# Moving the row-maximum stores from the ScalarE DMA queue to the SP queue, with the SP loads spread across the attention steps

A Trainium2 kernel in raw Bass, reviewed for correctness before it was run.

## The reference

~~~python
import numpy as np
import jax
import jax.numpy as jnp
def _softmax(x, axis=-1):
    return jax.nn.softmax(x, axis=axis)
def _gelu(x):
    return jax.nn.gelu(x, approximate=True)
def _silu(x):
    return jax.nn.silu(x)
def _sigmoid(x):
    return jax.nn.sigmoid(x)
def _layernorm(x, axis=-1, eps=1e-05):
    m = jnp.mean(x, axis=axis, keepdims=True)
    v = jnp.var(x, axis=axis, keepdims=True)
    return (x - m) / jnp.sqrt(v + eps)
def _scatter_add(tgt, idx, src, axis=0):
    return tgt.at[idx].add(src)
def _segment_sum(src, seg, n):
    return jax.ops.segment_sum(src, seg, n)
kernel_name = 'mk_flamingo_gated_d1_seqx_r8_4a3878'
def setup_inputs(seed: int=0):
    np.random.seed(seed)
    _w = jnp.asarray
    def _rec_inputs():
        import jax
        import jax.numpy as jnp
        _rk = jax.random.key(seed)
        x = -0.0002928 + 1 * jax.random.normal(jax.random.fold_in(_rk, 1), (16, 128, 128), jnp.float32)
        _lenS = 128 - jax.random.randint(jax.random.fold_in(_rk, 7), (16,), 0, max(1, 128 // 4) + 1, jnp.int32)
        _lenS2 = 128 - jax.random.randint(jax.random.fold_in(_rk, 8), (16,), 0, max(1, 128 // 4) + 1, jnp.int32)
        _ctx_1024P = jax.random.normal(jax.random.fold_in(_rk, 11), (16, 16, 128), jnp.float32)
        _ctx_1024c = jax.random.dirichlet(jax.random.fold_in(_rk, 511), 0.3 * jnp.ones((16,), jnp.float32), (16, 128))
        _ctx_1024t = jnp.einsum('bsk,bkd->bsd', _ctx_1024c, _ctx_1024P)
        _ctx_1024t = _ctx_1024t * jax.lax.rsqrt(jnp.mean(jnp.square(_ctx_1024t)) + 1e-12) * 0.953939
        ctx_1024 = -1.39393e-06 + 0.999914 * (_ctx_1024t + 0.3 * jax.random.normal(jax.random.fold_in(_rk, 611), (16, 128, 128), jnp.float32))
        _g = jax.random.normal(jax.random.fold_in(_rk, 9001), (2, 1), jnp.float32)
        _g = jnp.sign(_g) * jnp.maximum(jnp.abs(_g), 1.0) + (_g == 0) * 1.0
        g_xattn = _g[0]
        g_ffn = _g[1]
        return (x, ctx_1024, g_xattn, g_ffn)
    x, ctx_1024, g_xattn, g_ffn = _rec_inputs()
    def _L0_xattn_setup():
        import jax, jax.numpy as jnp
        import numpy as np
        D = 128
        H = 16
        HD = D // H
        SCALE = float(np.sqrt(HD))
        key = jax.random.key(seed)
        ks = jax.random.split(key, 12)
        B, T = (2, 256)
        std = 1.0 / np.sqrt(D)
        return {'query': jax.random.normal(ks[0], (B, T, D), jnp.float32), 'key_': jax.random.normal(ks[1], (B, T, D), jnp.float32), 'value': jax.random.normal(ks[2], (B, T, D), jnp.float32), 'Wq': jax.random.normal(ks[3], (D, D), jnp.float32) * std, 'bq': jax.random.normal(ks[4], (D,), jnp.float32) * std, 'Wk': jax.random.normal(ks[5], (D, D), jnp.float32) * std, 'bk': jax.random.normal(ks[6], (D,), jnp.float32) * std, 'Wv': jax.random.normal(ks[7], (D, D), jnp.float32) * std, 'bv': jax.random.normal(ks[8], (D,), jnp.float32) * std, 'Wo': jax.random.normal(ks[9], (D, D), jnp.float32) * std, 'bo': jax.random.normal(ks[10], (D,), jnp.float32) * std}
    _L0_xattn_all = _L0_xattn_setup()
    _L0_xattn_in = {k: v for k, v in _L0_xattn_all.items() if k in ('Wq', 'bq', 'Wk', 'bk', 'Wv', 'bv', 'Wo', 'bo')}
    del _L0_xattn_all
    def _L0_ffn_setup():
        import jax, jax.numpy as jnp
        import numpy as np
        B, S, D, E, K = (4, 256, 128, 8, 2)
        H = 4 * D
        key = jax.random.key(seed)
        ks = jax.random.split(key, 4)
        sc = lambda n: 1.0 / np.sqrt(n)
        return {'x': jax.random.normal(ks[0], (B, S, D), jnp.float32), 'gate_w': jax.random.normal(ks[1], (D, E), jnp.float32) * sc(D), 'gate_b': jnp.zeros((E,), jnp.float32), 'w1': jax.random.normal(ks[2], (E, D, H), jnp.float32) * sc(D), 'b1': jnp.zeros((E, H), jnp.float32), 'w2': jax.random.normal(ks[3], (E, H, D), jnp.float32) * sc(H), 'b2': jnp.zeros((E, D), jnp.float32)}
    _L0_ffn_all = _L0_ffn_setup()
    _L0_ffn_in = {k: v for k, v in _L0_ffn_all.items() if k in ('gate_w', 'gate_b', 'w1', 'b1', 'w2', 'b2')}
    del _L0_ffn_all
    return {'x': x, 'ctx_1024': ctx_1024, 'g_xattn': g_xattn, 'g_ffn': g_ffn, 'L0_xattn_Wq': _L0_xattn_in['Wq'], 'L0_xattn_bq': _L0_xattn_in['bq'], 'L0_xattn_Wk': _L0_xattn_in['Wk'], 'L0_xattn_bk': _L0_xattn_in['bk'], 'L0_xattn_Wv': _L0_xattn_in['Wv'], 'L0_xattn_bv': _L0_xattn_in['bv'], 'L0_xattn_Wo': _L0_xattn_in['Wo'], 'L0_xattn_bo': _L0_xattn_in['bo'], 'L0_ffn_gate_w': _L0_ffn_in['gate_w'], 'L0_ffn_gate_b': _L0_ffn_in['gate_b'], 'L0_ffn_w1': _L0_ffn_in['w1'], 'L0_ffn_b1': _L0_ffn_in['b1'], 'L0_ffn_w2': _L0_ffn_in['w2'], 'L0_ffn_b2': _L0_ffn_in['b2']}
def reference(x, ctx_1024, g_xattn, g_ffn, L0_xattn_Wq, L0_xattn_bq, L0_xattn_Wk, L0_xattn_bk, L0_xattn_Wv, L0_xattn_bv, L0_xattn_Wo, L0_xattn_bo, L0_ffn_gate_w, L0_ffn_gate_b, L0_ffn_w1, L0_ffn_b1, L0_ffn_w2, L0_ffn_b2):
    import jax
    import jax.numpy as jnp
    def _L0_xattn_ref(query, key_, value, Wq, bq, Wk, bk, Wv, bv, Wo, bo):
        import jax, jax.numpy as jnp
        import numpy as np
        D = 128
        H = 16
        HD = D // H
        SCALE = float(np.sqrt(HD))
        B, Tq, _ = query.shape
        Q = (query @ Wq.T + bq).reshape(B, Tq, H, HD).transpose(0, 2, 1, 3)
        K = (key_ @ Wk.T + bk).reshape(B, -1, H, HD).transpose(0, 2, 1, 3)
        V = (value @ Wv.T + bv).reshape(B, -1, H, HD).transpose(0, 2, 1, 3)
        scores = jnp.einsum('bhqd,bhkd->bhqk', Q, K) / SCALE
        attn = jax.nn.softmax(scores, axis=-1)
        ctx = jnp.einsum('bhqk,bhkd->bhqd', attn, V)
        ctx = ctx.transpose(0, 2, 1, 3).reshape(B, Tq, D)
        return ctx @ Wo.T + bo
    def _L0_ffn_ref(x, gate_w, gate_b, w1, b1, w2, b2):
        import jax, jax.numpy as jnp
        import numpy as np
        B, S, D, E, K = (4, 256, 128, 8, 2)
        H = 4 * D
        Bx, Sx, Dx = x.shape
        n_exp = w1.shape[0]
        logits = jnp.einsum('bsd,de->bse', x, gate_w) + gate_b
        scores = jax.nn.softmax(logits, axis=-1)
        topk_s, topk_i = jax.lax.top_k(scores, K)
        onehot = jax.nn.one_hot(topk_i, n_exp, dtype=scores.dtype)
        dispatch = jnp.einsum('bske,bsk->bse', onehot, topk_s)
        xf = x.reshape(-1, Dx)
        wf = dispatch.reshape(-1, n_exp)
        out = jnp.zeros_like(xf)
        for i in range(n_exp):
            wi = wf[:, i:i + 1]
            h = jax.nn.relu(xf * wi @ w1[i] + b1[i])
            y = h @ w2[i] + b2[i]
            out = jnp.where(wi > 0, y, out)
        return out.reshape(Bx, Sx, Dx)
    x = x + jnp.tanh(g_xattn[0]) * _L0_xattn_ref(_layernorm(x, axis=-1), ctx_1024, ctx_1024, L0_xattn_Wq, L0_xattn_bq, L0_xattn_Wk, L0_xattn_bk, L0_xattn_Wv, L0_xattn_bv, L0_xattn_Wo, L0_xattn_bo)
    x = x + jnp.tanh(g_ffn[0]) * _L0_ffn_ref(_layernorm(x, axis=-1), L0_ffn_gate_w, L0_ffn_gate_b, L0_ffn_w1, L0_ffn_b1, L0_ffn_w2, L0_ffn_b2)
    return x
_drawn_inputs = setup_inputs
def setup_inputs(seed=0):
    import zlib
    import numpy as np
    out = dict(_drawn_inputs(seed))
    spreads = {'L0_ffn_gate_b': (0.0, 0.1), 'L0_ffn_b1': (0.0, 0.1), 'L0_ffn_b2': (0.0, 0.1)}
    factors = {}
    for name, (base, spread) in spreads.items():
        noise = np.random.default_rng([zlib.crc32(name.encode()), seed]).standard_normal(out[name].shape)
        drawn = base * np.exp(spread * noise) if base else spread * noise
        out[name] = jnp.asarray(drawn.astype(out[name].dtype))
    for name, factor in factors.items():
        out[name] = (out[name] * factor).astype(out[name].dtype)
    return out
~~~

## The kernel before

This version passed the check below.

Parts that the change does not touch are left out, as marked.

~~~python
import numpy as np
import concourse.bass as bass
from concourse import mybir
from contextlib import ExitStack
SEQS, QLEN, D = 16, 128, 128
HEADS, HD = 16, 8
EXPERTS, HID = 8, 512
TOKENS = SEQS * QLEN
P = 128
CHUNK = 4
CT = CHUNK * QLEN
CHUNKS = SEQS // CHUNK
PAIRS = HEADS // 2
TERMS = 6
SLOTS = 8
HALVES = 2
ROWS = 64
RING = 2
NPART = 3
VW = HD + 1
VZ = 2 * VW
HC = HID // P
CAP = TOKENS + P
TILES = TOKENS // P + EXPERTS - 1
XW = D + EXPERTS
RW = 144
SCALE_AT, SHIFT_AT, TOKEN_AT = XW, XW + 1, XW + 2
WROW = HID + HC * D + HC
WARM = 10
EPS = 1e-5
GROUP = CHUNK
GROUPS = SEQS // GROUP
EARLY = -(-((SEQS - GROUP) * QLEN - EXPERTS * (P - 1)) // P)
LATE = TILES - EARLY
FIRST_PACK = (("wk", D), ("bk", 1), ("wq", D), ("bq", 1), ("ident", P), ("bv", 1))
VALUE_PACK = (("wv", D),)
LATE_PACK = (("wo", D), ("wog", EXPERTS), ("gate_w", EXPERTS), ("centre", P), ("wo_rows", D), ("bo_col", 1),
             ("expert_no", EXPERTS), ("region", EXPERTS), ("upto", EXPERTS * EXPERTS), ("tiles_no", TILES),
             ("token_no", SEQS), ("row_no", 1), ("spare", RW))
HALF_PACK = (("identb", P), ("before", P))
ROW_PACK = (("bo", D), ("bog", EXPERTS), ("gate_b", EXPERTS), ("gates", 2))
TERM_PARTS = {"q": (0, 1, 2, 0, 1, 0), "k": (0, 0, 0, 1, 1, 2)}
def build(nc, io):
    fp32, bf16 = mybir.dt.float32, mybir.dt.bfloat16
    i32, u32 = mybir.dt.int32, mybir.dt.uint32
    ALU, ACT, AX = mybir.AluOpType, mybir.ActivationFunctionType, mybir.AxisListType
    ds = bass.ds
    rows_dram = nc.dram_tensor("rows_dram", [EXPERTS * CAP + P, RW], fp32, kind="Internal").ap()
    with ExitStack() as ctx:
        def sb(name, shape, dt=fp32):
            return ctx.enter_context(nc.sbuf_tensor(name, shape, dt))
        def sem(name):
            return ctx.enter_context(nc.semaphore(name))
# ... lines 54 to 64 left out
        wox = field("late", LATE_PACK, "wo", XW)
        (_, wog, gate_w, centre, wo_rows, bo_col, expert_no, region, upto, tiles_no, token_no, row_no, spare) = (
            field("late", LATE_PACK, n) for n, _ in LATE_PACK)
        upto = upto.rearrange("p (e f) -> p e f", e=EXPERTS)
# ... lines 69 to 74 left out
        gwc = sb("gwc", [P, EXPERTS])
        b2g = sb("b2g", [P, EXPERTS, D])
        x = sb("x", [P, SEQS, XW])
        routed = sb("routed", [P, SEQS, RW])
        ctxT = sb("ctxT", [P, TOKENS])
        stats = sb("stats", [P, SEQS, 6])
# ... lines 81 to 88 left out
        part = {n: [sb(f"{n}_part{u}", [P, NPART, CT], bf16) for u in range(RING)] for n in "kq"}
        stack = {n: sb(f"{n}_stack", [P, CHUNKS, PAIRS, CT], bf16) for n in "qk"}
        qst, kst = stack["q"], stack["k"]
        vall = sb("vall", [P, SEQS, PAIRS, 2 * VZ])
        smax = [sb(f"smax{u}", [P, 2, PAIRS]) for u in range(2)]
        nmax = [sb(f"nmax{u}", [P, 2, 2, PAIRS], bf16) for u in range(2)]
        nmaxT = [sb(f"nmaxT{u}", [4 * PAIRS, P], bf16) for u in range(2)]
        probs = [sb(f"probs{u}", [P, HALVES, 2, CHUNK, P]) for u in range(2)]
        oT = [sb(f"oT{u}", [P, HALVES, P]) for u in range(2)]
# ... lines 98 to 119 left out
        R, LOADS = 6, 12
# ... lines 121 to 123 left out
        def take(n, place_):
            used[place_] += n
            assert used[place_] <= spaces[place_].shape[-1]
            return spaces[place_][:, used[place_] - n:used[place_]]
        wexp = sb("wexp", [P, EXPERTS, WROW])
        w1cur = [take(HID + HC, "q") for u in range(R)]
        rows = [take(RW, "q") for t in range(TILES)]
        scaled = [take(D, "q") for u in range(R)]
        rowsT = [take(P, "q") for u in range(R)]
        hidT = [take(HC * P, "k").rearrange("p (c t) -> p c t", c=HC) for u in range(R)]
        result = [take(D, "k") for t in range(TILES)]
        pairs = [ctx.enter_context(nc.psum_tensor(f"pair{i}", [P, 2 * CT], fp32)) for i in range(3)]
        act_bank, dve_bank = (ctx.enter_context(nc.psum_tensor(f"bank{i}", [P, CT], fp32)) for i in (6, 7))
# ... lines 137 to 144 left out
        ranks = dve_bank[:, 424:424 + (GROUP + 1) * EXPERTS].rearrange("p (t e) -> p t e", e=EXPERTS)
        s_first, s_wv, s_row, s_half, s_late, s_b2 = (
            sem(f"{n}_loaded") for n in ("first_pack", "value_pack", "row_pack", "half_pack", "late_pack", "b2_rows"))
        s_xin = [sem(f"x_{c}_loaded") for c in range(CHUNKS)]
        s_cin = [sem(f"ctx_{c}_loaded") for c in range(CHUNKS)]
        s_slots = [sem(f"other_slots_{c}_filled") for c in range(CHUNKS)]
        s_clear = {n: sem(f"{n}_stack_cleared") for n in "kq"}
        s_ones, s_vzero, s_azero = sem("ones_ready"), sem("v_columns_ready"), sem("act_bank_cleared")
        s_gates, s_spare = sem("gates_ready"), sem("spare_stored")
        s_veps, s_rstd, s_shift1 = sem("variance_plus_eps_ready"), sem("rstd_ready"), sem("row_shift_and_std_ready")
        s_xn = {e: sem(f"xn_ready_by_{e}") for e in ("act", "dve", "pool")}
        s_xt, s_xtc = sem("xn_transposed"), sem("xnT_ready")
        s_proj, s_high, s_rest, s_mid, s_low = (
            {n: sem(f"{n}_{what}") for n in "kq"} for what in ("projected", "high_ready", "rest_ready", "middle_ready", "low_ready"))
        s_stack = {n: [sem(f"{n}_stack_{c}_filled") for c in range(CHUNKS)] for n in "kq"}
        s_v, s_vc = sem("v_projected"), sem("v_ready")
        s_gwp, s_gwc, s_gox, s_wog = (sem(n) for n in ("gate_centred", "gwc_ready", "gate_products_ready", "wog_ready"))
        s_xgp, s_xg, s_xb = sem("x_gate_products_ready"), sem("x_gate_ready"), sem("x_plus_bias_ready")
        s_pool, s_chain = sem("pool_own_order"), sem("dve_own_order")
        s_s1, s_mx, s_nm, s_mt, s_mtc = (sem(n) for n in (
            "score_halves_ready", "maxima_halves_taken", "max_split", "max_transposed", "max_copied"))
        s_mrow = [sem(f"max_rows_stored_{u}") for u in range(4)]
        s_s2, s_exp, s_pv, s_ot, s_ott = (sem(n) for n in (
            "shifted_halves_ready", "probs_halves_ready", "pv_done", "pv_evacuated", "pv_transposed"))
# ... lines 169 to 179 left out
        s_out = sem("results_stored")
        s_wexp, s_b2g, s_w1 = sem("expert_weights_loaded"), sem("b2_gated"), sem("w1_in_place")
        s_z, s_tt, s_ttc, s_up, s_ra, s_rv, s_down, s_xb2, s_res = (sem(n) for n in (
            "rows_scaled", "rows_transposed", "rowsT_ready", "hidden_ready", "relu_by_act", "relu_by_dve",
# ... lines 184 to 196 left out
        def tok(u):
            return slice(u * QLEN, (u + 1) * QLEN)
        def seq_of(n):
            return n // CHUNK, tok(n % CHUNK)
        ALL_STACK = 16 * TERMS
        LAG_MT, LAG_S2, LAG_PV, LAG_HT = 1, 3, 4, 5
        STEPS = SEQS + LAG_HT
        FRONT_K, FRONT_Q, FRONT_G = {2: 2, 6: 3}, {3: 2, 7: 3}, {4: 2, 8: 3}
        CHOOSE, WEIGH, PLACE = {10: 0, 14: 1}, {11: 0, 15: 1}, {11: 0, 15: 1, 19: 2}
        def items(n):
            return [n - lag if 0 <= n - lag < SEQS else None for lag in (0, LAG_MT, LAG_S2, LAG_PV, LAG_HT)]
        def pair_uses():
            for n in range(STEPS):
                q, _, s, _, _ = items(n)
                for t in range(HALVES):
                    if s is not None:
                        yield "shifted", s, t
                    if q is not None:
                        yield "score", q, t
                if n in FRONT_K:
# ... lines 217 to 224 left out
                return bank[{"k": (0, 3), "q": (2, 5)}[n][c]]
            return bank[2 * home[n, c, 0]]
        def turned_bank(c):
            return bank[(1, 4)[c]] if c < 2 else bank[2 * home["k", c, 0] + 1]
        def value_bank(c):
            return bank[(6, 7)[c]] if c < 2 else bank[2 * home["q", c, 0] + 1]
        def group(g):
            return slice(g * GROUP, (g + 1) * GROUP)
        def out_place(t):
            if t < EARLY - 1:
                return bank[6][:, t * D:(t + 1) * D]
            return bank[5 + (t - EARLY + 1) % 2][:, 0:D]
        block = ctx.enter_context(nc.Block())
        @block.sync
        def _(sp):
            def load_x(c):
                sp.dma_start(x[:, chunk(c), 0:D], io["x"][:, chunk(c), :]).then_inc(s_xin[c], 16)
            def load_ctx(c):
                sp.dma_start(ctxT[:, c * CT:(c + 1) * CT], io["ctxT"][:, c * CT:(c + 1) * CT]).then_inc(s_cin[c], 16)
            def slots(c):
                zeros = io["zeros"].to_broadcast([2 * HD, PAIRS * CT])
                for n, slot, source in (("k", 6, io["minus"]), ("k", 7, zeros), ("q", 6, zeros), ("q", 7, zeros)):
                    sp.dma_start(stack[n][slot:P:SLOTS, c].rearrange("r g t -> r (g t)"), source).then_inc(s_slots[c], 16)
            def fill(n, c, k):
                if k == 0:
                    sp.wait_ge(s_high[n], c + 1)
                elif k == 1 and c == 0:
                    sp.wait_ge(s_mid[n], 1)
                else:
                    sp.wait_ge(s_low[n], c + 1)
                for s in range(TERMS):
                    if TERM_PARTS[n][s] == k:
                        sp.dma_start(stack[n][s:P:SLOTS, c], part[n][c % RING][:, k, :]).then_inc(s_stack[n][c], 16)
            def fill_lower(n, c):
                fill(n, c, 1)
                fill(n, c, 2)
            load_x(0)
            load_x(1)
            load_ctx(1)
            for c in range(2, CHUNKS):
                load_x(c)
                load_ctx(c)
            sp.wait_ge(s_clear["k"], 1)
            sp.dma_start(kst[6:P:32, 0].rearrange("r g t -> r (g t)"), io["minus"][0:2 * HD:4, :]).then_inc(s_slots[0], 16)
            sp.wait_ge(s_clear["q"], 1)
            for c in range(CHUNKS):
                for n in "kq":
                    fill(n, c, 0)
                    fill_lower(n, c)
                if c + 1 < CHUNKS:
                    slots(c + 1)
            sp.dma_start(b2g[:, :, :].rearrange("p e d -> p (e d)"), io["b2"].to_broadcast([P, EXPERTS * D])).then_inc(s_b2, 16)
            sp.wait_ge(s_late, 16)
            fronts = rows_dram[0:EXPERTS * CAP, :].rearrange("(e r) w -> r e w", r=CAP)[0:P]
            sp.dma_start(fronts, spare.unsqueeze(1).to_broadcast([P, EXPERTS, RW])).then_inc(s_spare, 16)
            sp.dma_start(rows_dram[EXPERTS * CAP:EXPERTS * CAP + P, :], spare).then_inc(s_spare, 16)
            for e in range(EXPERTS):
                sp.dma_start(wexp[:, e, :], io["wexp"][e * P:(e + 1) * P, :]).then_inc(s_wexp, 16)
            def load_tile(t):
                first = sp.value_load(tab[0:1, TILES + t:TILES + t + 1], min_val=0, max_val=EXPERTS * CAP)
                wait(sp, s_z, t - LOADS + 1)
                sp.dma_start(rows[t], rows_dram[ds(first, P), :]).then_inc(s_tile[t % LOADS], 16)
            sp.wait_ge(s_taba, 1)
            sp.wait_ge(s_scat, 16 * (SEQS - GROUP))
            for t in range(EARLY):
                load_tile(t)
            sp.wait_ge(s_tabb, 1)
            sp.wait_ge(s_spare, 32)
            sp.wait_ge(s_scat_last, 16 * GROUP)
            for t in range(EARLY, TILES):
                load_tile(t)
            sp.wait_ge(s_out, 16 * TILES)
        @block.gpsimd
        def _(pool):
            order = Order(pool, s_pool)
            G = nc.gpsimd
            order.after(G.memset(power[:, :], -0.5))
            G.memset(kst[:, 0].rearrange("p g t -> p (g t)").bitcast(fp32), 0.0).then_inc(s_clear["k"], 1)
            G.memset(vall[:, :, :, VW:VZ + VW], 0.0)
            G.memset(vall[:, :, :, VZ + VW + HD:2 * VZ], 1.0)
            G.memset(vall[:, :, :, HD:VW], 1.0).then_inc(s_vzero, 1)
            def powers(c):
                pool.wait_ge(s_veps, c + 1)
                G.tensor_tensor(rstd[:, chunk(c)], veps[:, chunk(c)], power[:, chunk(c)], ALU.pow).then_inc(s_rstd, 1)
                pool.wait_ge(s_rstd, c + 1)
                order.after(G.tensor_tensor(shift[:, chunk(c)], mv[:, chunk(c), 0], rstd[:, chunk(c)], ALU.mult))
                order.after(G.tensor_scalar(shift[:, chunk(c)], shift[:, chunk(c)], -1.0, 0.0, ALU.mult, ALU.add))
                G.tensor_tensor(std[:, chunk(c)], veps[:, chunk(c)], rstd[:, chunk(c)], ALU.mult).then_inc(s_shift1, 1)
            def normalise(c):
                wait(pool, s_xt, c - RING + 1)
                for b in range(CHUNK):
                    at = c * CHUNK + b
                    ins = G.tensor_scalar(xn[c % RING][:, b, :], x[:, at, 0:D], rstd[:, at:at + 1], shift[:, at:at + 1],
                                          ALU.mult, ALU.add)
                ins.then_inc(s_xn["pool"], 1)
            def lower_parts(n, c):
                pool.wait_ge(s_rest[n], c + 1)
                if c >= RING:
                    pool.wait_ge(s_stack[n][c - RING], ALL_STACK)
                order.after(G.tensor_copy(part[n][c % RING][:, 1, :], rest[n][c % RING][:, :]))
                G.tensor_tensor(part[n][c % RING][:, 2, :], rest[n][c % RING][:, :], part[n][c % RING][:, 1, :], ALU.subtract)\
                 .then_inc(s_low[n], 1)
            def add_bias(c):
                if c == 0:
                    pool.wait_ge(s_gates, 1)
                    pool.wait_ge(s_wog, 1)
                    order.after(G.tensor_tensor(box, box, gates[:, 0:1].to_broadcast([P, XW]), ALU.mult))
                pool.wait_ge(s_xg, c + 1)
                G.tensor_tensor(x[:, chunk(c), :], x[:, chunk(c), :], box.unsqueeze(1).to_broadcast([P, CHUNK, XW]), ALU.add)\
                 .then_inc(s_xb, 1)
            def powers2(g):
                pool.wait_ge(s_veps2, g + 1)
                G.tensor_tensor(rstd2[:, group(g)], veps2[:, group(g)], power[:, group(g)], ALU.pow).then_inc(s_rstd2, 1)
            def scatter(seqs):
                for t in seqs:
                    pool.wait_ge(s_routed, t // GROUP + 1)
                    pool.indirect_dma_start(rows_dram, bass.IndirectOffsetOnAxis(ap=rowpos[:, t:t + 1], axis=0),
                                            routed[:, t, :], None).then_inc(s_scat if t < SEQS - GROUP else s_scat_last, 16)
            def split_max(n):
# ... lines 344 to 348 left out
            def gate_b2():
                pool.wait_ge(s_b2, 16)
                G.tensor_scalar(b2g[:, :, :].rearrange("p e d -> p (e d)"), b2g[:, :, :].rearrange("p e d -> p (e d)"),
                                gates[:, 1:2], 0.0, ALU.mult, ALU.add).then_inc(s_b2g, 1)
            powers(0)
# ... lines 354 to 403 left out
            for t in range(TILES):
# ... lines 405 to 407 left out
                pool.wait_ge(s_res, t + 1)
                pool.indirect_dma_start(io["out"], bass.IndirectOffsetOnAxis(ap=token[:, t:t + 1].bitcast(u32), axis=0), result[t], None,
                                        bounds_check=TOKENS - 1, oob_is_err=False).then_inc(s_out, 16)
        @block.scalar
        def _(act):
            A = nc.scalar.activation
            act.dma_start(packs["first"][:, :], io["first"]).then_inc(s_first, 16)
            act.dma_start(ctxT[:, 0:CT], io["ctxT"][:, 0:CT]).then_inc(s_cin[0], 16)
            act.wait_ge(s_ones, 1)
            A(junk[:, :], onesb[:, 0:1], ACT.Exp)
            act.dma_start(packs["value"][:, :], io["value"]).then_inc(s_wv, 16)
            act.dma_start(packs["late"][:, :], io["late"]).then_inc(s_late, 16)
            act.dma_start(packs["row"][:, :], io["row"].to_broadcast([P, packs["row"].shape[1]])).then_inc(s_row, 16)
            act.dma_start(packs["half"][:, :], io["half"]).then_inc(s_half, 16)
            act.wait_ge(s_first, 16)
            def high(n, c):
# ... lines 424 to 426 left out
                A(part[n][c % RING][:, 0, :], front_bank(n, c), ACT.Identity, bias=bk if n == "k" else bq)\
                    .then_inc(s_high[n], 1)
            def middle(n):
                act.wait_ge(s_rest[n], 1)
                A(part[n][0][:, 1, :], rest[n][0][:, :], ACT.Copy).then_inc(s_mid[n], 1)
            def turn_out(c):
                act.wait_ge(s_xt, c + 1)
                wait(act, s_xg, c - RING + 1)
                A(xnT[c % RING][:, :], turned_bank(c), ACT.Copy).then_inc(s_xtc, 1)
            def values(c):
                act.wait_ge(s_v, c + 1)
                for r in range(2):
                    at = r * (VZ + VW)
                    ins = A(vall[:, chunk(c), :, at:at + HD].rearrange("p b j d -> p (b j) d"),
                            value_bank(c).rearrange("p (m r d) -> p m r d", r=2, d=HD)[:, :, r, :], ACT.Copy)
                ins.then_inc(s_vc, 1)
            high("k", 0)
            act.wait_ge(s_shift1, 1)
            act.wait_ge(s_xin[0], 16)
            A(xn[0][:, 3, :], x[:, 3, 0:D], ACT.Identity, bias=shift[:, 3:4], scale=rstd[:, 3:4]).then_inc(s_xn["act"], 1)
            middle("k")
            turn_out(0)
            high("q", 0)
            middle("q")
            high("k", 1)
            act.wait_ge(s_vzero, 1)
            values(0)
            act.wait_ge(s_row, 16)
            A(gates[:, :], gate_in, ACT.Tanh).then_inc(s_gates, 1)
            turn_out(1)
            high("q", 1)
            values(1)
            act.wait_ge(s_late, 16)
            act.wait_ge(s_vc, 1)
            A(act_bank[:, :].rearrange("p (k d) -> p k d", d=P), spare[:, 0:P].unsqueeze(1).to_broadcast([P, CHUNK, P]), ACT.Copy)\
                .then_inc(s_azero, 1)
            def exponent(s, t):
                if t == 0:
                    wait(act, s_pv, s - 1)
                act.wait_ge(s_s2, HALVES * s + t + 1)
                A(probs[s % 2][:, t].rearrange("p h g q -> p (h g q)"), pairs[home["shifted", s, t]][:, :], ACT.Exp,
                  scale=HD ** -0.5).then_inc(s_exp, 1)
            def gate_exp(g):
                act.wait_ge(s_shift, g + 1)
                A(escore[:, group(g), :], shifted[:, group(g), :], ACT.Exp).then_inc(s_gexp, 1)
            def store_max(m):
                wait(act, s_mrow[m % 4], 16 * (m // 4))
                if m >= 2:
                    act.wait_ge(s_mrow[(m - 2) % 4], 16 * ((m - 2) // 4 + 1))
                A(nmaxT[m % 2][:, :], max_turned, ACT.Copy).then_inc(s_mtc, 1)
                c, u = seq_of(m)
                act.wait_ge(s_mtc, m + 1)
                act.dma_start(qst[6:P:32, c, :, u], nmaxT[m % 2][:, :]).then_inc(s_mrow[m % 4], 16)
            for n in range(STEPS):
                q, m, s, v, h = items(n)
                if s is not None:
                    exponent(s, 0)
                if s is not None and n >= SEQS:
                    exponent(s, 1)
                if v is not None:
                    act.wait_ge(s_pv, v + 1)
                if m is not None:
                    act.wait_ge(s_mt, m + 1)
                if h is not None:
                    act.wait_ge(s_ht, h + 1)
                if m is not None:
                    store_max(m)
                if v is not None:
                    wait(act, s_ott, v - 1)
                    A(oT[v % 2][:, :, :], pv_out, ACT.Copy).then_inc(s_ot, 1)
                if h is not None:
                    wait(act, s_wo, h)
                    A(headsT[:, :], heads_turned, ACT.Identity, bias=bv).then_inc(s_htc, 1)
                if s is not None and n < SEQS:
                    exponent(s, 1)
                if n in FRONT_K:
                    high("k", FRONT_K[n])
                    turn_out(FRONT_K[n])
                if n in FRONT_Q:
                    high("q", FRONT_Q[n])
                    values(FRONT_Q[n])
                if n in CHOOSE:
                    gate_exp(CHOOSE[n])
                if n == 18:
                    gate_exp(2)
            def copy_w1(t):
                e = act.value_load(tab[0:1, t:t + 1], min_val=0, max_val=EXPERTS - 1)
                A(w1cur[t % R], wexp[:, ds(e, 1), HC * D:WROW].rearrange("p a w -> p (a w)"), ACT.Copy).then_inc(s_w1, 1)
            def scale_rows(t):
                act.wait_ge(s_tile[t % LOADS], 16 * (t // LOADS + 1))
                wait(act, s_tt, t - R + 1)
                A(scaled[t % R], rows[t][:, 0:D], ACT.Identity, bias=rows[t][:, SHIFT_AT:SHIFT_AT + 1],
                  scale=rows[t][:, SCALE_AT:SCALE_AT + 1]).then_inc(s_z, 1)
            def turn_rows(t):
                act.wait_ge(s_tt, t + 1)
                wait(act, s_up, t - R + 1)
                A(rowsT[t % R], bank[0][:, 0:P], ACT.Copy).then_inc(s_ttc, 1)
            def relu(t):
                act.wait_ge(s_up, t + 1)
                wait(act, s_down, t - R + 1)
                for c in range(HC if t < EARLY else HC - 1):
                    ins = A(hidT[t % R][:, c, :], bank[1 + t % 2][:, c * P:(c + 1) * P], ACT.Relu,
                            bias=w1cur[t % R][:, HID + c:HID + c + 1])
                ins.then_inc(s_ra, 1)
            act.wait_ge(s_taba, 1)
            act.wait_ge(s_wexp, 16 * EXPERTS)
            for t in range(EARLY):
                copy_w1(t)
                if t == 1:
                    gate_exp(GROUPS - 1)
            for first, last in ((0, EARLY), (EARLY, TILES)):
                scale_rows(first)
                for t in range(first, last + 1):
                    if t + 1 < last:
                        scale_rows(t + 1)
                    if t < last:
                        turn_rows(t)
                    if t > first:
                        relu(t - 1)
        @block.vector
        def _(dve):
            order = Order(dve, s_chain)
            V = nc.vector
            V.memset(onesb[:, :], 1.0).then_inc(s_ones, 1)
            V.memset(qst[:, 0].rearrange("p g t -> p (g t)").bitcast(fp32), 0.0).then_inc(s_clear["q"], 1)
            for g in range(GROUPS):
                V.memset(chosenb[g][:, GROUP, :], 0.0)
            V.memset(done[:, EXPERTS:EXPERTS + 1], 0.0)
            V.memset(again[:, 0:EARLY], 0)
            V.memset(limit[:, EXPERTS:EXPERTS + 1], float(EXPERTS * CAP + P))
            V.memset(routed[:, :, SCALE_AT:RW], 0.0)
            def first_stats(c):
                dve.wait_ge(s_xin[c], 16)
# ... lines 560 to 574 left out
            def x_gate(c, where):
                V.tensor_tensor(x[:, chunk(c), D:XW], where.rearrange("p (t e) -> p t e", e=EXPERTS),
                                std[:, chunk(c)].unsqueeze(2).to_broadcast([P, CHUNK, EXPERTS]), ALU.mult).then_inc(s_xg, 1)
            first_stats(0)
            dve.wait_ge(s_rstd, 1)
# ... lines 580 to 590 left out
            first_stats(2)
            dve.wait_ge(s_late, 16)
            V.tensor_copy(routed[:, :, TOKEN_AT].bitcast(i32), token_no.bitcast(i32))
            first_stats(3)
# ... lines 595 to 620 left out
            GE = [P, GROUP, EXPERTS]
            def wide(a):
                return a.unsqueeze(2).to_broadcast(GE)
            def all_rows(a):
                return a.unsqueeze(1).to_broadcast(GE)
            def choose(g):
                of = group(g)
# ... lines 628 to 632 left out
                order.after(ins)
                V.tensor_tensor(shifted[:, of, :], top[:, of, :], top[:, of, 0:1].to_broadcast(GE), ALU.subtract)\
                 .then_inc(s_shift, 1)
                for t in range(g * GROUP, (g + 1) * GROUP):
# ... lines 637 to 670 left out
            def past_ends(tiles, of_each):
                shape = [P, tiles, EXPERTS]
                order.after(V.tensor_tensor(tab8[:, :, :], upto, of_each.unsqueeze(1).to_broadcast(E88), ALU.mult))
                order.after(V.reduce_sum(ends[:, :], tab8[:, :, :], axis=AX.X))
                order.after(V.tensor_tensor(past[:, 0:tiles, :], ends[:, :].unsqueeze(1).to_broadcast(shape),
                                            tiles_no[:, 0:tiles].unsqueeze(2).to_broadcast(shape), ALU.is_le))
                order.after(V.reduce_sum(tile_e[:, 0:tiles], past[:, 0:tiles, :], axis=AX.X))
                if tiles == LATE:
                    V.tensor_tensor(past_limit[:, :, :], past[:, :, :], limit_step[:, :].unsqueeze(1).to_broadcast(shape), ALU.mult)
                order.after(V.tensor_tensor(past[:, 0:tiles, :], past[:, 0:tiles, :],
                                            adjust[:, :].unsqueeze(1).to_broadcast(shape), ALU.mult))
                order.after(V.reduce_sum(tile_r[:, 0:tiles], past[:, 0:tiles, :], axis=AX.X))
            def early_counts():
# ... lines 684 to 686 left out
                order.after(V.tensor_copy(full[:, :], count_i[:, :]))
                order.after(V.tensor_scalar(adjust[:, :], full[:, :], -float(P), float(CAP), ALU.mult, ALU.add))
            def early_table():
                past_ends(EARLY, full[:, :])
# ... lines 691 to 699 left out
            def late_table():
# ... lines 701 to 707 left out
                order.after(V.tensor_tensor(adjust[:, :], behind[:, :], left[:, :], ALU.subtract))
                order.after(V.tensor_scalar(adjust[:, :], adjust[:, :], float(P), float(CAP), ALU.mult, ALU.add))
                past_ends(LATE, left[:, :])
                order.after(V.tensor_scalar(tile_at[:, :], tiles_no[:, 0:LATE], float(P), first_at[:, 0:1], ALU.mult, ALU.add))
# ... lines 712 to 718 left out
            def weighted_heads(v):
# ... lines 720 to 722 left out
                V.tensor_tensor(heads_out[:, :, :, :], turned[:, :, :, 0:HD],
                                rsum[:, :, :].unsqueeze(3).to_broadcast([P, PAIRS, 2, HD]), ALU.mult).then_inc(s_norm, 1)
            def add_x(h):
                dve.wait_ge(s_xb, h // CHUNK + 1)
                V.scalar_tensor_tensor(out=routed[:, h, 0:XW], in0=projected, scalar=gates[:, 0:1], in1=x[:, h, :],
                                       op0=ALU.mult, op1=ALU.add).then_inc(s_x1, 1)
            for n in range(STEPS):
                q, m, s, v, h = items(n)
                if q is not None:
                    maxima(q, 0)
                if n in CHOOSE:
# ... lines 734 to 736 left out
                if 0 <= n - LAG_HT - 1 < SEQS:
                    moments(n - LAG_HT - 1)
                if q is not None:
                    maxima(q, 1)
                if 0 <= n - LAG_HT - 1 < SEQS:
# ... lines 742 to 746 left out
                if n in FRONT_Q:
                    take_rest("q", FRONT_Q[n])
                if v is not None:
                    dve.wait_ge(s_ott, v + 1)
                if h is not None:
                    dve.wait_ge(s_wo, h + 1)
                if n in FRONT_G:
                    dve.wait_ge(s_xgp, FRONT_G[n] - 1)
                if n in PLACE:
                    dve.wait_ge(s_rank, PLACE[n] + 1)
                if v is not None:
                    weighted_heads(v)
                if h is not None:
                    add_x(h)
                if n in FRONT_G:
# ... lines 762 to 782 left out
            def copy_w1(t, e):
                wait(dve, s_up, t - R + 1)
                wait(dve, s_ra, t - R + 1)
                V.tensor_copy(w1cur[t % R], wexp[:, ds(e, 1), HC * D:WROW].rearrange("p a w -> p (a w)")).then_inc(s_w1, 1)
            def add_b2(t, e):
                dve.wait_ge(s_tile[t % LOADS], 16 * (t // LOADS + 1))
                V.tensor_tensor(result[t], rows[t][:, 0:D], b2g[:, ds(e, 1), :].rearrange("p a d -> p (a d)"), ALU.add)\
                 .then_inc(s_xb2, 1)
            def relu(t):
# ... lines 792 to 822 left out
        def _(pe):
            M, T = nc.tensor.matmul, nc.tensor.transpose
# ... lines 825 to 843 left out
            def keep_warm(times):
                for k in range(times):
                    M(bank[7], onesb[:, :], onesb[:, 0:1].to_broadcast([P, CT]), start=True, stop=True)
            pe.wait_ge(s_ones, 1)
            keep_warm(WARM)
# ... lines 849 to 855 left out
            project_q(0)
            pe.wait_ge(s_late, 16)
            M(bank[1][:, 0:EXPERTS], centre, gate_w, start=True, stop=True).then_inc(s_gwp, 1)
            project_k(1)
# ... lines 860 to 862 left out
            M(bank[1][:, 8:16], wo_rows, gwc[:, :], start=True, stop=True)
            M(bank[1][:, 16:24], bo_col.to_broadcast([P, P]), gwc[:, :], start=True, stop=True)
            gate_of_x(0, bank[1][:, 64:96])
            pe.wait_ge(s_xn["pool"], 1)
# ... lines 867 to 893 left out
            def scores(q, t):
                c, u = seq_of(q)
                if q % CHUNK == 0 and t == 0:
                    for n in "kq":
# ... lines 898 to 901 left out
                for g in range(CHUNK * t, CHUNK * (t + 1)):
                    for hp in range(2):
                        at = CT * hp + P * (g % CHUNK)
                        ins = M(out[:, at:at + P], qst[rows64(hp), c, g, u], kst[rows64(hp), c, g, u], start=True, stop=True)
                ins.then_inc(s_s1, 1)
            def shifted_scores(s, t):
                c, u = seq_of(s)
                if t == 0:
                    pe.wait_ge(s_mrow[s % 4], 16 * (s // 4 + 1))
                pair_free(("shifted", s, t))
                out = pairs[home["shifted", s, t]]
                for g in range(CHUNK * t, CHUNK * (t + 1)):
                    for hp in range(2):
                        at = CT * hp + P * (g % CHUNK)
                        ins = M(out[:, at:at + P], kst[rows64(hp), c, g, u], qst[rows64(hp), c, g, u], start=True, stop=True)
                ins.then_inc(s_s2, 1)
            def rank(g):
                pe.wait_ge(s_oh, g + 1)
                M(ranks, before, chosenb[g][:, :, :], start=True, stop=False)
                for b in range(GROUP):
                    ins = M(ranks[:, b + 1:, :], onesb[:, :], chosenb[g][:, b:b + 1, :].to_broadcast([P, GROUP - b, EXPERTS]),
                            start=False, stop=b == GROUP - 1)
                ins.then_inc(s_rank, 1)
            for n in range(STEPS):
                q, m, s, v, h = items(n)
                if s is not None:
                    shifted_scores(s, 0)
                    if n >= SEQS:
                        shifted_scores(s, 1)
                if q is not None:
                    scores(q, 0)
                if m is not None or v is not None or h is not None:
                    if n == LAG_MT:
                        pe.wait_ge(s_azero, 1)
                    wait(pe, s_ot, min(n - LAG_PV, SEQS))
                    wait(pe, s_mtc, min(n - LAG_MT, SEQS))
                    wait(pe, s_htc, n - LAG_HT)
                if v is not None:
                    pe.wait_ge(s_exp, HALVES * (v + 1))
                    pe.wait_ge(s_vc, v // CHUNK + 1)
# ... lines 942 to 946 left out
                    ins.then_inc(s_pv, 1)
                if m is not None:
                    pe.wait_ge(s_nm, m + 1)
                    T(max_turned, nmax[m % 2][:, :, :, :].rearrange("p h s g -> p (h s g)"), identb).then_inc(s_mt, 1)
                if h is not None:
                    pe.wait_ge(s_norm, h + 1)
                    T(heads_turned, heads_out[:, :, :, :].rearrange("p j r d -> p (j r d)"), ident).then_inc(s_ht, 1)
                if s is not None and n < SEQS:
                    shifted_scores(s, 1)
                if q is not None:
                    scores(q, 1)
                if n in FRONT_K:
# ... lines 959 to 963 left out
                if n in FRONT_Q:
# ... lines 965 to 967 left out
                    project_q(c)
                if v is not None or h is not None or n in FRONT_G or n in PLACE:
                    pe.wait_ge(s_vc, 2)
                    wait(pe, s_norm, min(n - LAG_PV, SEQS))
# ... lines 972 to 988 left out
            rank(GROUPS - 1)
            pe.wait_ge(s_wexp, 16 * EXPERTS)
            def turn_rows(t):
                pe.wait_ge(s_z, t + 1)
# ... lines 993 to 1023 left out
def kernel(x, ctx_1024, g_xattn, g_ffn, L0_xattn_Wq, L0_xattn_bq, L0_xattn_Wk, L0_xattn_bk, L0_xattn_Wv, L0_xattn_bv,
# ... lines 1025 to 1039 left out
    values = {
# ... lines 1041 to 1047 left out
        "expert_no": np.tile(e.astype(f), (P, 1)), "region": np.tile((e * CAP + P).astype(f), (P, 1)),
        "upto": np.tile((e[None, :] <= e[:, None]).astype(f).reshape(1, -1), (P, 1)),
        "tiles_no": np.tile(np.arange(TILES, dtype=f), (P, 1)),
# ... lines 1051 to 1063 left out
    for name, v in arrays.items():
        v = np.ascontiguousarray(v)
        feed[f"in_{name}"] = v
        io[name] = nc.dram_tensor(f"in_{name}", v.shape, mybir.dt.from_np(v.dtype), kind="ExternalInput").ap()
    io["out"] = nc.dram_tensor("out", [TOKENS, D], mybir.dt.float32, kind="ExternalOutput").ap()
# ... lines 1069 to 1072 left out
~~~

## The change

ScalarE should only copy the transposed maxima out of PSUM; the wait on its own copy and the DMA issue that followed move to SP. SP becomes a loop over the sixteen sequences. In each trip it stores one set of max rows into `qst`, and from m = 2 on it then issues scheduled other work: stack fills for chunks 2 and 3, the `b2` and padding transfers, or one expert's weights. On ScalarE the maximum copy also moves behind the `oT` and `headsT` copies, so those two evacuations go first.

~~~diff
--- before.py
+++ after.py
@@ -266,21 +266,31 @@
                 load_ctx(c)
             sp.wait_ge(s_clear["k"], 1)
             sp.dma_start(kst[6:P:32, 0].rearrange("r g t -> r (g t)"), io["minus"][0:2 * HD:4, :]).then_inc(s_slots[0], 16)
             sp.wait_ge(s_clear["q"], 1)
-            for c in range(CHUNKS):
+            for c in range(2):
                 for n in "kq":
                     fill(n, c, 0)
                     fill_lower(n, c)
-                if c + 1 < CHUNKS:
-                    slots(c + 1)
-            sp.dma_start(b2g[:, :, :].rearrange("p e d -> p (e d)"), io["b2"].to_broadcast([P, EXPERTS * D])).then_inc(s_b2, 16)
-            sp.wait_ge(s_late, 16)
-            fronts = rows_dram[0:EXPERTS * CAP, :].rearrange("(e r) w -> r e w", r=CAP)[0:P]
-            sp.dma_start(fronts, spare.unsqueeze(1).to_broadcast([P, EXPERTS, RW])).then_inc(s_spare, 16)
-            sp.dma_start(rows_dram[EXPERTS * CAP:EXPERTS * CAP + P, :], spare).then_inc(s_spare, 16)
-            for e in range(EXPERTS):
-                sp.dma_start(wexp[:, e, :], io["wexp"][e * P:(e + 1) * P, :]).then_inc(s_wexp, 16)
+                slots(c + 1)
+            def padding():
+                sp.dma_start(b2g[:, :, :].rearrange("p e d -> p (e d)"), io["b2"].to_broadcast([P, EXPERTS * D])).then_inc(s_b2, 16)
+                sp.wait_ge(s_late, 16)
+                fronts = rows_dram[0:EXPERTS * CAP, :].rearrange("(e r) w -> r e w", r=CAP)[0:P]
+                sp.dma_start(fronts, spare.unsqueeze(1).to_broadcast([P, EXPERTS, RW])).then_inc(s_spare, 16)
+                sp.dma_start(rows_dram[EXPERTS * CAP:EXPERTS * CAP + P, :], spare).then_inc(s_spare, 16)
+            later = {2: lambda: fill("k", 2, 0), 3: lambda: fill("q", 2, 0), 4: lambda: fill_lower("k", 2),
+                     5: lambda: fill_lower("q", 2), 6: lambda: (fill("k", 3, 0), slots(3)), 7: lambda: fill("q", 3, 0),
+                     8: lambda: fill_lower("k", 3), 9: lambda: fill_lower("q", 3), 10: padding}
+            for m in range(SEQS):
+                c, u = seq_of(m)
+                sp.wait_ge(s_mtc, m + 1)
+                sp.dma_start(qst[6:P:32, c, :, u], nmaxT[m % 2][:, :]).then_inc(s_mrow[m % 4], 16)
+                if m in later:
+                    later[m]()
+                if m >= SEQS - EXPERTS:
+                    e = m - (SEQS - EXPERTS)
+                    sp.dma_start(wexp[:, e, :], io["wexp"][e * P:(e + 1) * P, :]).then_inc(s_wexp, 16)
             def load_tile(t):
                 first = sp.value_load(tab[0:1, TILES + t:TILES + t + 1], min_val=0, max_val=EXPERTS * CAP)
                 wait(sp, s_z, t - LOADS + 1)
                 sp.dma_start(rows[t], rows_dram[ds(first, P), :]).then_inc(s_tile[t % LOADS], 16)
@@ -468,16 +478,13 @@
                   scale=HD ** -0.5).then_inc(s_exp, 1)
             def gate_exp(g):
                 act.wait_ge(s_shift, g + 1)
                 A(escore[:, group(g), :], shifted[:, group(g), :], ACT.Exp).then_inc(s_gexp, 1)
-            def store_max(m):
+            def copy_max(m):
                 wait(act, s_mrow[m % 4], 16 * (m // 4))
                 if m >= 2:
                     act.wait_ge(s_mrow[(m - 2) % 4], 16 * ((m - 2) // 4 + 1))
                 A(nmaxT[m % 2][:, :], max_turned, ACT.Copy).then_inc(s_mtc, 1)
-                c, u = seq_of(m)
-                act.wait_ge(s_mtc, m + 1)
-                act.dma_start(qst[6:P:32, c, :, u], nmaxT[m % 2][:, :]).then_inc(s_mrow[m % 4], 16)
             for n in range(STEPS):
                 q, m, s, v, h = items(n)
                 if s is not None:
                     exponent(s, 0)
@@ -488,16 +495,16 @@
                 if m is not None:
                     act.wait_ge(s_mt, m + 1)
                 if h is not None:
                     act.wait_ge(s_ht, h + 1)
-                if m is not None:
-                    store_max(m)
                 if v is not None:
                     wait(act, s_ott, v - 1)
                     A(oT[v % 2][:, :, :], pv_out, ACT.Copy).then_inc(s_ot, 1)
                 if h is not None:
                     wait(act, s_wo, h)
                     A(headsT[:, :], heads_turned, ACT.Identity, bias=bv).then_inc(s_htc, 1)
+                if m is not None:
+                    copy_max(m)
                 if s is not None and n < SEQS:
                     exponent(s, 1)
                 if n in FRONT_K:
                     high("k", FRONT_K[n])
~~~

## The check

The check is the build for the chip, then a run in the instruction-level simulator with its race detector on. The run must end, and the outputs must be finite and agree with the reference within bounds. The ways it can end:

A. it passes
B. a data race: two accesses to the same memory (SBUF, PSUM or DRAM) that nothing orders, a PSUM bank conflict among them
C. a semaphore race: a wait that different increments can meet, or an increment or clear that is not ordered with a wait and can change what the wait sees
D. deadlock or hang: instructions wait on each other for ever, whether the build finds the cycle, the simulator stops, or the run times out
E. NaN or inf turns up in an output or on the way
F. wrong values: finite, but they differ from the reference by more than the check allows
G. a read of memory that was never written or still holds another tile's data, or an access out of bounds
H. the build refuses the kernel: no space, an operand or instruction that the hardware rules do not allow, or a check of the builder such as low-precision accumulation
I. the chip stops the program with an error

## The review, before the run

**Deadlock on SP (highest risk).** SP is in order, so every `later[m]` now stands before the store of max m+1. `shifted_scores(s, 0)` needs store s at PE step s+3, and `copy_max(m)` needs store m-2.
- ScalarE makes copy m at step m+1. `later[2]` and `later[3]` need `s_high` of 3, posted at ScalarE steps 2 and 3. `later[6]` and `later[7]` need 4, posted at steps 6 and 7. All are posted before SP can reach the wait.
- `later[4]` and `later[5]` need `s_low` of 3 from GpSimd. They hold back only stores 5 and 6, first needed at PE steps 8 and 9. Chunk 2 is needed by `scores(8)` at step 8, so its lower parts had to precede `split_max(8)` in the old code too.
- Chunk 3 has the same margin: `later[8]` and `later[9]` hold back stores 9 and 10, needed at steps 12 and 13. `scores(12)` comes at step 12.
- The fills for chunks 0 and 1 now stand before store 0. A cycle would need `lower_parts("q", 1)` to come after `split_max(3)` on GpSimd. ScalarE runs `high("q", 1)` before its step loop, so that is unlikely.

**`s_b2` (least trusted).** `padding` runs at m = 10, after copy 10, which depends on GpSimd's `split_max(10)`. `gate_b2` waits `s_b2` on GpSimd, and its call site is not shown. If it stood before `split_max(10)`, GpSimd would wait on itself through PE, ScalarE and SP. The old load already came after the last chunk-3 fill, and `b2g` is used only in the expert phase. A call that early would have risked stalling the maxima, so a later one is likelier.

**`nmaxT`.** ScalarE writes it, and SP's DMA reads it after `sp.wait_ge(s_mtc, m + 1)`. The next writer, `copy_max(m + 2)`, waits for `s_mrow[m % 4]` at the full count. The two slots are safe across queues.

**`s_mrow`.** Each semaphore carries stores m, m+4, and so on, 16 each.
- `copy_max(m + 4)` waits for store m before it posts `s_mtc`, and SP issues store m+4 only after that. Two stores never share a semaphore in flight.
- PE's wait for store m (step m+3) precedes its transpose of m+4 (step m+5), so a later increment cannot meet it.
- `s_mtc` has one producer engine and only rises; SP lagging behind it is harmless.

**`qst` slot 6.** The zeros from `slots(3)`, issued at m = 6, must land before store 12. `scores(12)` has to read chunk 3 complete, and the chain scores, maxima, split, transpose, copy, SP orders the store behind it. Stores touch only columns `u` of rows `6:P:32`, after both score halves of that sequence were read.

**`act_bank`.** ScalarE still waits `s_pv`, `s_mt` and `s_ht` before any of the three reads. PE still waits `s_ot`, `s_mtc` and `s_htc` before the next writes. The order of the three copies therefore cannot collide with PE. The `s_ott` and `s_wo` waits now ahead of `copy_max` refer to PE step n-1 or earlier, already behind the transpose of step n.

**Removed ScalarE wait.** `act.wait_ge(s_mtc, m + 1)` also drained ScalarE. The other ScalarE outputs reused in the step loop keep their own guards: `oT` by `s_ott`, `headsT` by `s_wo`, `probs` by `s_pv`, `xnT` by `s_xg`, the high part in `part` by `s_stack`.

**Counts.** `s_stack[n][c]` still gets 3+2+1 transfers, 96, equal to `ALL_STACK`. `s_wexp` gets eight loads at m = 8 to 15, 128 in total, waited for as `16 * EXPERTS`. `s_spare` still reaches 32, and `slots` runs once each for chunks 1, 2 and 3.

**Reuse of stack space.** `rows` loads follow `s_taba` or `s_tabb` as before. PE observes every store before the tables, so moving the queue removes no ordering.

**Build and numerics.** Shapes, dtypes and access patterns are the old ones. SP may issue a plain HWDGE copy just as ScalarE does (the Trainium skill, "DMA: Bandwidth & Descriptors"). The lambdas bind constants. No arithmetic changes.

Chances: A 0.82, B 0.04, C 0.03, D 0.07, E 0.005, F 0.01, G 0.01, H 0.01, I 0.005.

Forecast: A

## The result

The version passed the check. It also gave the right result on a Trainium2 chip.

## Which parts matter

Each of these was run through the same check:

- the change without its part at lines 270 to 270 (from `for c in range(CHUNKS):`) of the kernel before: was refused by the build ("IndexError: index 4 for dimension 1 is out of range [0, 4) for [128, 4, 8, 512]. Note bass does not support negative indexing. /   line 1076, in kernel: build(nc, io) /   line 238, in build: @block.sync")
- the change without its part at lines 274 to 282 (from `if c + 1 < CHUNKS:`) of the kernel before: deadlocked ("DeadlockException: Deadlock detected! / simulate(): machine quiescent with 8 timeline(s) still parked — deadlock: /   core 0 I-119: parked on SemWait { wait: SyncWait { sync_type: semaphore, id: 196, ant_name: Some("early_table_ready"), wait_mode: sem_ge_imm, wait_value: Some(1), wait_reg: None }, receive_overhead_ns: 0 }")
- the change without its part at lines 477 to 479 (from `c, u = seq_of(m)`) of the kernel before: failed with a data race ("RaceCondition: Single-core race (core 0) / WRITE(q_stack) without proper synchronization with prior op READ(q_stack) which is PE instruction #109, but this WRITE is only synchronized with PE instructions through #78. The current op is SDMA packets on HWDGE queue of SP (qSPDynamicHW) engines 0,1,2,3 (#40 on engine 0). / Prior Instruction I-3120 :  PE Matmult wait:S[maxima_halves_taken]>=5 out=[dt.float32@pair1_set:[[1024, 128], [1, 128]]] in=[dt.bfloat16@q_stack_set:[[16384, 64], [1, 128]], dt.bfloat16@k_stack_set:[[16384, 64], [1, 128]]] start_tensor_cal")

## Why

**One store per sequence.** The move adds `sp.dma_start(qst[6:P:32, c, :, u], nmaxT[m % 2][:, :])` on SP and removes the same store from ScalarE. Two runs show that both halves are needed.

- With the ScalarE lines kept, the check reported a race: an SP write of `q_stack`, not ordered with an earlier PE read. Both queues then store each sequence and both add 16 to `s_mrow[m % 4]`. PE's wait `pe.wait_ge(s_mrow[s % 4], 16 * (s // 4 + 1))` can be met by ScalarE's store alone while SP's copy is still to come.
- The reported read waits for `maxima_halves_taken` >= 5, that is, the first half of sequence 2, and writes `pair1`. If the three pairs are handed out in turn in the order of `pair_uses`, this is `shifted_scores(0, 0)`. The line that assigns `home` is left out, so this reading is an inference.
- With the SP block left out, no store remains. The fills for chunks 2 and 3 are gone too, but `scores` first needs them at step 8. PE begins step 3 with `shifted_scores(0, 0)`, which waits for 16 on `s_mrow[0]`. ScalarE begins step 3 with `exponent(0, 0)`, which waits for that PE work. Nothing later can raise `s_mrow[0]`, so the tables are never made. The one printed waiter stands on `early_table_ready`; its engine is not printed, and `sp.wait_ge(s_taba, 1)` fits the name.

**Buffers between engines.** SP reads `nmaxT[m % 2]` only after `sp.wait_ge(s_mtc, m + 1)`. `copy_max(m + 2)` overwrites that buffer only after `s_mrow[m % 4]` holds the full count for store m. Stores m and m+4 share a semaphore, but `wait(act, s_mrow[m % 4], 16 * (m // 4))` in `copy_max(m + 4)` lets the second begin only after the first has landed.

**SP order.** Each `later[m]` stands after store m and before store m+1. The chunk 2 high fills wait for `s_high` of 3. ScalarE posts these at steps 2 and 3, before copies 2 and 3, which it makes at steps 3 and 4. The chunk 3 high fills wait for 4, posted at steps 6 and 7, before copies 6 and 7 at steps 7 and 8. These waits cannot hold SP back for good.

The lower fills wait for GpSimd, whose `lower_parts` for chunks 2 and 3 wait for the stacks of chunks 0 and 1. `for c in range(2):` puts those fills ahead of store 0.

**The bound of that loop.** The index is not the only reason to change it. Keeping `CHUNKS` was refused by the build, because `slots(c + 1)` is now unconditional and asks for chunk 4. Had the old guard stayed with it, SP would wait before store 0 for `s_high["q"]` of 3. ScalarE posts that at the end of step 3, after `exponent(0, 0)`, which needs `shifted_scores(0, 0)` and so store 0. That would be a cycle by the code (not run).

**Counts.** `s_stack` still receives 6 transfers, 96, per name and chunk. `s_wexp` receives eight loads, 128, in trips m = 8 to 15.

**PSUM.** `copy_max` now follows the copies to `oT` and `headsT`. The three waits `s_pv`, `s_mt` and `s_ht` still precede all three reads, and PE waits for all three copies before its next writes.

**Not settled.** No run tests the moved `copy_max` call alone, or other positions in `later`. The places of `lower_parts` and `gate_b2` in GpSimd's stream are left out. The pass shows that they cause no deadlock here, not by what margin. No timing is shown.

## On a chip

The result states that the version also gave the right result on a Trainium2 chip, so what stays open is other timing and whether the move saves time; neither is shown. DMAs on one queue are not ordered by the queue, as the Trainium skill's "DMA: Bandwidth & Descriptors" page says, so the moved stores rely on the code's waits for full counts, multiples of 16, on `s_mrow` among other semaphores.

## The review in hindsight

The forecast was right. The deciding step was to put SP's new order against ScalarE's steps with numbers: "`later[2]` and `later[3]` need `s_high` of 3, posted at ScalarE steps 2 and 3", both ahead of the copies that let SP reach those fills. The second was the pair of guards on `nmaxT` and `s_mrow`. The run with both stores kept confirms how much rests there: with a second source of increments, PE's wait no longer covers SP's write.

Two suspicions were closed by likelihood only. "ScalarE runs `high("q", 1)` before its step loop, so that is unlikely" speaks of ScalarE, while the question was GpSimd's order. The `s_b2` argument also rests on a call site that is left out above. The review said so in the second case, and the pass shows that neither is a deadlock.

The review noted that fills for chunks 0 and 1 now stand before store 0, but did not work out why chunks 2 and 3 must not. `exponent(0, 0)` precedes `high("q", 2)` in ScalarE's step 3, and that is why the loop before store 0 cannot take in chunk 2.

## What to carry to other kernels

When a DMA moves from one queue to another, check that exactly one issuer is left for each transfer: here a store kept on both queues gave a race, and a store on neither gave a deadlock. On the queue that receives it, compare each wait placed before the transfer with the step at which the other engine posts it. Check that the buffer's next writer and the transfer's reader wait for the full count. When a loop's bound changes, read its body for a guard that was dropped with it.
